# A change to a kernel

A Trainium2 kernel in Tile for eight cores. Each change is traced through the code before it is run; then its result is given, and at the end why.

## The inputs

From the reference program:

~~~python
kernel_name = 'mk_flamingo_gated_d1_seqx_r4_3d3011'
~~~

The reference program's inputs, by name, type and shape, before any split over the cores:

~~~text
x: bfloat16 [4, 512, 512]
ctx_1024: bfloat16 [4, 512, 256]
g_xattn: bfloat16 [1]
g_ffn: bfloat16 [1]
L0_xattn_in_proj_w: bfloat16 [512, 256]
L0_xattn_conv_w: bfloat16 [512, 4]
L0_xattn_conv_b: bfloat16 [512]
L0_xattn_x_proj_w: bfloat16 [48, 512]
L0_xattn_dt_proj_w: bfloat16 [512, 16]
L0_xattn_dt_proj_b: bfloat16 [512]
L0_xattn_A_log: bfloat16 [512, 16]
L0_xattn_D: bfloat16 [512]
L0_ffn_Wr: bfloat16 [32, 512]
L0_ffn_U: bfloat16 [32, 512, 16]
L0_ffn_V: bfloat16 [32, 16, 512]
L0_ffn_attr: bfloat16 [32, 32]
L0_ffn_Wa: bfloat16 [1, 32]
~~~

## The kernel

This version passes the check below. Lines that stand in the diff are not repeated here, as marked.

~~~python
import functools
from types import SimpleNamespace
from concourse import bass, mybir
from concourse.libnrt import (
    TRN2_NUM_CORES_PER_NODE,
    PhysicalAddress,
    get_dma_mask_from_physical,
    logical_to_physical_core_id,
)
from concourse.masks import make_identity
from concourse.kernels.custom_comms.operand import DstId, remote_transfer
F32 = mybir.dt.float32
BF = mybir.dt.bfloat16
ALU = mybir.AluOpType
# ... lines 15 to 24 stand in the diff
    b = ("core_a", "core_b")
    return {
        "x": (b, None, None),
        "ctx_1024": (b, None, None),
        "L0_xattn_dt_proj_w": ("hbm", None),
        "L0_xattn_dt_proj_b": ("hbm",),
        "L0_xattn_A_log": ("hbm", None),
        "L0_xattn_D": ("hbm",),
    }
def _engines(mask, k):
    out, m = 0, 0
    for e in range(16):
        if mask >> e & 1 and m < k:
            out |= 1 << e
            m += 1
    assert m == k, (mask, k)
    return out
@functools.cache
def _plan(node_id_4):
    phys_of = [logical_to_physical_core_id(lg, node_id_4, trn_type="TRN2") for lg in range(NODE)]
    progs = {}
    for lg, ps in enumerate(phys_of):
        base = lg - lg % 8
        rank = lg % 8
        me, mate, root = ps, phys_of[base + (rank ^ 1)], phys_of[base]
        m_mate = get_dma_mask_from_physical(ps, mate)
        e_mate = _engines(m_mate, 8)
        e_self = _engines(get_dma_mask_from_physical(ps, ps) & ~e_mate, 8)
        e_root = _engines(get_dma_mask_from_physical(ps, root), 8)
        progs[ps] = (rank, (me, e_self), (mate, e_mate), (root, e_root))
    return tuple(progs[ph] for ph in range(NODE))
def kernel(tc, ins, outs):
    engines = {mybir.EngineType.PE, mybir.EngineType.Activation, mybir.EngineType.DVE,
               mybir.EngineType.Pool, mybir.EngineType.SP}
    with (
        tc.sbuf_pool(name="const", bufs=1) as cp,
        tc.sbuf_pool(name="work", bufs=6) as wp,
        tc.sbuf_pool(name="small", bufs=2) as sp,
        tc.psum_pool(name="psA", bufs=2) as psA,
        tc.psum_pool(name="psB", bufs=3) as psB,
        tc.psum_pool(name="psY", bufs=1) as psY,
        tc.manual_schedule(engines=engines),
    ):
        _emit(tc, ins, outs[0], cp, wp, sp, psA, psB, psY)
def _emit(tc, ins, out, cp, wp, sp, psA, psB, psY):
    nc = tc.nc
    V, S, G, T, SY = nc.vector, nc.scalar, nc.gpsimd, nc.tensor, nc.sync
    x, ctx = ins["x"], ins["ctx_1024"]
    P = "L0_xattn_"
    n_arms = NODE if _plan(0) == _plan(1) else 4 * NODE
    U32 = mybir.dt.uint32
    def cst(shape, dt, name):
        return cp.tile(shape, dt, name=name)
    def pa(shape, dt=F32):
        return psA.tile(shape, dt, name="pa")
    def pbt(shape, dt=F32):
        return psB.tile(shape, dt, name="pb")
    ctx_s = cst([128, 4, 256], BF, "ctx_s")
    w_s = cst([128, 4, 256], BF, "w_s")
    xp_s = cst([48, 512], BF, "xp_s")
    cw_s = cst([128, 4, 4], BF, "cw_s")
    cb_s = cst([128, 4], BF, "cb_s")
    dtw_s = cst([128, 2, 16], BF, "dtw_s")
    dtb_s = cst([128, 2], BF, "dtb_s")
    al_s = cst([128, 2, 16], BF, "al_s")
    D_s = cst([128, 2], BF, "D_s")
    gx_s = cst([128, 2], BF, "gx_s")
    xz_s = cst([128, 2, 512], BF, "xz_s")
    xr_s = cst([128, NCH, 512], BF, "xr_s")
    U_s = cst([128, 4, 512], BF, "U_s")
    V_s = cst([128, 4, 512], BF, "V_s")
    wr_s = cst([32, 512], BF, "wr_s")
    at_s = cst([32, 32], BF, "at_s")
    wa_s = cst([32, 1], BF, "wa_s")
    scr = nc.dram_tensor("c_rows", [N, L], BF)
    scrB = nc.dram_tensor("b_diag", [128, 4 * 64 * N], BF)
    S.dma_start(out=w_s[:], in_=ins[P + "in_proj_w"][:, :].rearrange("(t p) d -> p t d", p=128))
    SY.dma_start(out=ctx_s[:], in_=ctx[0].rearrange("(t p) d -> p t d", p=128))
    S.dma_start(out=cw_s[:], in_=ins[P + "conv_w"][:, :].rearrange("(t p) k -> p t k", p=128))
    SY.dma_start(out=xp_s[:], in_=ins[P + "x_proj_w"][:, :])
    SY.dma_start(out=dtw_s[:], in_=ins[P + "dt_proj_w"][:, :].rearrange("(t p) k -> p t k", p=128))
    SY.dma_start(out=cb_s[:], in_=ins[P + "conv_b"][:].rearrange("(t p) -> p t", p=128))
    SY.dma_start(out=dtb_s[:], in_=ins[P + "dt_proj_b"][:].rearrange("(t p) -> p t", p=128))
    SY.dma_start(out=al_s[:], in_=ins[P + "A_log"][:, :].rearrange("(t p) k -> p t k", p=128))
    SY.dma_start(out=D_s[:], in_=ins[P + "D"][:].rearrange("(t p) -> p t", p=128))
    warm = cst([128, 512], BF, "warm")
    V.memset(warm[:].bitcast(U32), 0)
    hs = SY.partition_id() % 2
    for t in range(2):
        SY.dma_start(out=xz_s[:, t, :], in_=x[0, bass.ds(hs * 256 + t * 128, 128), :])
    SY.dma_start(out=scrB[:, :].rearrange("p (a f) -> p a f", a=8), in_=warm[:].unsqueeze(1).broadcast_to([128, 8, 512]))
    SY.dma_start(out=wr_s[:], in_=ins["L0_ffn_Wr"][:, :])
# ... lines 117 to 123 stand in the diff
    load_u(0)
    ident = cst([128, 128], BF, "ident")
    make_identity(nc, ident[:])
    G.dma_start(out=gx_s[:, 0:1], in_=ins["g_xattn"][:].unsqueeze(0).broadcast_to([128, 1]))
    G.dma_start(out=gx_s[:, 1:2], in_=ins["g_ffn"][:].unsqueeze(0).broadcast_to([128, 1]))
    S.preload_act_table_set("silu_and_others")
    pw = pbt([128, 512])
    for i in range(7):
        T.matmul(pw[:], warm[:, 0:128], warm[:], start=True, stop=True)
    idS = cst([128, 64], BF, "idS")
    G.tensor_tensor(idS[:], ident[:, 0:64], ident[:, 64:128], ALU.add)
    idN = cst([128, 64, NH], BF, "idN")
    G.tensor_copy(idN[:], idS[:].unsqueeze(2).broadcast_to([128, 64, NH]))
    mhalf = cst([128, 2], F32, "mhalf")
    V.memset(mhalf[:], -0.5)
    mone = cst([128, 1], F32, "mone")
    V.memset(mone[:], -1.0)
    eps = cst([128, 1], F32, "eps")
    V.memset(eps[:], 1e-5)
    ncmean = cst([128, 128], BF, "ncmean")
# ... lines 144 to 152 stand in the diff
    dtT = cst([16, 2, 128], BF, "dtT")
    W2T = cst([128, 4, 256], BF, "W2T")
    cwf = cst([128, 4, 4], F32, "cwf")
    cbf = cst([128, 4], F32, "cbf")
    cdg = cst([128, 4, 4, 128], BF, "cdg")
    dtbf = cst([128, 2], F32, "dtbf")
    Df = cst([128, 2], F32, "Df")
    tg = cst([128, 2], F32, "tg")
    u = cst([128, 4, L], BF, "u")
    uo = cst([128, 2, L], BF, "uo")
    sz = cst([128, 2, L], BF, "sz")
    xd = cst([N, L], BF, "xd")
    BT = cst([128, 4, N], BF, "BT")
    dgB = cst([128, 4, 64, N], BF, "dgB")
    dgH = cst([128, 4, 64, NH], BF, "dgH")
    nA = cst([128, 2, N], F32, "nA")
    delta = cst([128, 2, L], F32, "delta")
    duP = cst([128, 2, 4, 256], BF, "duP")
    G.memset(duP[:].rearrange("p a b c -> p (a b c)").bitcast(U32), 0)
    duT = cst([128, 2, 2, 4, 128], BF, "duT")
# ... lines 173 to 179 stand in the diff
            for d in range(2):
                T.transpose(q[:, d, t * 128:(t + 1) * 128], w_s[:, 2 * eh + t, d * 128:(d + 1) * 128], ident[:])
        V.tensor_copy(wT[:, :, eh * 256:(eh + 1) * 256], q[:])
    for d in range(2):
        q = pbt([128, 512], BF)
        for t in range(4):
            T.transpose(q[:, t * 128:(t + 1) * 128], ctx_s[:, t, d * 128:(d + 1) * 128], ident[:])
        S.copy(ctxT[:, d, :], q[:])
    tr_w(0)
    G.tensor_copy(cwf[:, 1:4], cw_s[:, 1:4])
    V.tensor_copy(cwf[:, 0:1], cw_s[:, 0:1])
    def mk_cdg(e):
        eng = V if e < 1 else G
        for k in range(4):
            eng.tensor_scalar(cdg[:, e, k, :], ident[:], cwf[:, e, k:k + 1], 1.0, ALU.mult, ALU.mult)
    def in_proj(e):
        q = pbt([128, 512])
        for d in range(2):
            T.matmul(q[:], wT[:, d, e * 128:(e + 1) * 128], ctxT[:, d, :], start=d == 0, stop=d == 1)
        if e == 0:
            S.copy(xin[:, e, 3:], q[:])
        else:
            V.tensor_copy(xin[:, e, 3:], q[:])
    def conv(e):
        q = pbt([128, 512])
        for k in range(4):
            T.matmul(q[:], cdg[:, e, k, :], xin[:, e, k:k + L], start=k == 0, stop=k == 3)
        S.activation(u[:, e, :], q[:], AF.Silu, bias=cbf[:, e:e + 1])
    mk_cdg(0)
    in_proj(0)
    tr_w(1)
    G.tensor_copy(cbf[:], cb_s[:])
    in_proj(1)
    mk_cdg(1)
    mk_cdg(2)
    mk_cdg(3)
    G.tensor_copy(dtbf[:], dtb_s[:])
    G.tensor_copy(Df[:], D_s[:])
    q = pa([128, 4, 48], BF)
    for e in range(4):
        T.transpose(q[:, e, :], xp_s[:, e * 128:(e + 1) * 128], ident[0:48, 0:48])
    S.copy(xpT[:], q[:])
    q = pa([16, 2, 128], BF)
    for e in range(2):
        T.transpose(q[:, e, :], dtw_s[:, e, :], ident[:])
    S.copy(dtT[:], q[:])
    st6 = cst([128, 2, 6], F32, "st6")
    mvz = cst([128, 2, 2], F32, "mvz")
    rz = cst([128, 2], F32, "rz")
    nmz = cst([128, 2], F32, "nmz")
    mrz = cst([128, 2], F32, "mrz")
    sg = cst([128, 2, L], BF, "sg")
    def z_stats(t):
        V.bn_stats(st6[:, t, :], xz_s[:, t, :])
        V.bn_aggr(mvz[:, t, :], st6[:, t, :])
    def z_rstd():
        V.tensor_scalar(rz[:], mvz[:, :, 1], 1e-5, None, ALU.add)
        G.tensor_tensor(rz[:], rz[:], mhalf[:], ALU.pow)
        G.tensor_tensor(mrz[:], mvz[:, :, 0], rz[:], ALU.mult)
        G.tensor_scalar(nmz[:], mrz[:], -1.0, 1.0, ALU.mult, ALU.mult)
    def z_silu(t):
        S.activation(sg[:, t, :], xz_s[:, t, :], AF.Silu, scale=rz[:, t:t + 1], bias=nmz[:, t:t + 1])
    def z_scale(t):
        G.tensor_scalar(sz[:, t, :], sg[:, t, :], tg[:, 0:1], 1.0, ALU.mult, ALU.mult)
    z_stats(0)
    z_stats(1)
    z_rstd()
    in_proj(2)
    conv(0)
    in_proj(3)
    for k in range(2):
        q = pa([128, 2, 256])
        for j in range(2):
            T.matmul(q[:, j, :], xp_s[0:16, (2 * k + j) * 128:(2 * k + j + 1) * 128],
                     dtT[:].rearrange("p a b -> p (a b)"), start=True, stop=True)
        V.tensor_copy(W2T[:, 2 * k:2 * k + 2], q[:])
    S.activation(tg[:], gx_s[:], AF.Tanh)
    z_silu(0)
    conv(1)
    for e in range(2):
        G.tensor_scalar(Ddg[:, e, :], ident[:], Df[:, e:e + 1], 1.0, ALU.mult, ALU.mult)
    conv(2)
    z_silu(1)
    conv(3)
    S.preload_act_table_set("natural_log_exp_and_others")
    pd = {}
    H = [slice(0, 256), slice(256, 512)]
    def dt_mm(e):
        pd[e] = pa([128, L])
        for k in range(3):
            T.matmul(pd[e][:], W2T[:, k, e * 128:(e + 1) * 128], u[:, k, :], start=k == 0, stop=False, skip_group_check=True)
    def dt_mm_last(e):
        for c in range(2):
            T.matmul(pd[e][:, H[c]], W2T[:, 3, e * 128:(e + 1) * 128], u[:, 3, H[c]], start=False, stop=True, skip_group_check=True)
    def sp_min(e, sl, eng=V):
        eng.tensor_scalar(mn[:, e, sl], pd[e][:, sl], dtbf[:, e:e + 1], 60.0, ALU.add, ALU.min)
    def sp_act(e, sl):
        S.activation(mn[:, e, sl], mn[:, e, sl], AF.Exp)
        S.activation(mn[:, e, sl], mn[:, e, sl], AF.Ln, bias=1.0)
    def sp_max(e, sl):
        V.scalar_tensor_tensor(delta[:, e, sl], pd[e][:, sl], dtbf[:, e:e + 1], mn[:, e, sl], ALU.add, ALU.max)
    def mk_du(e, c, eng, hr):
        blk = slice(0, 4) if c is None else slice(2 * c, 2 * c + 2)
        sl = slice(0, L) if c is None else H[c]
        eng.tensor_tensor(
            duP[:, e, blk].rearrange("p i (q k) -> p i q k", k=64)[:, :, 0:4:3, :],
            delta[:, e, sl].rearrange("p (i h k) -> p i h k", h=2, k=64),
            u[:, bass.ds(hr * 2 + e, 1), sl].rearrange("p o (i h k) -> p (o i) h k", h=2, k=64), ALU.mult)
    def mk_duT(e, c, eng=None):
        q = pbt([128, 2, 2, 128], BF)
        for i in range(2):
            for h in range(2):
                T.transpose(q[:, h, i, :], duP[:, e, 2 * c + i, h * 128:(h + 1) * 128], ident[:])
        (eng or V.tensor_copy)(duT[:, e, :, 2 * c:2 * c + 2], q[:])
    def mk_dgH(c):
        for lb in range(2 * c, 2 * c + 2):
            V.tensor_tensor(dgH[:, lb], idN[:], BT[:, lb, 0:NH].unsqueeze(1).broadcast_to([128, 64, NH]), ALU.mult)
    def diag(lb, n0, n1):
        return dgH[:, lb, :, n0:n1] if n1 <= NH else dgB[:, lb, :, n0:n1]
    dt_mm(0)
    dt_mm_last(0)
    q = pbt([128, 4, N])
    for lb in range(4):
        for e in range(4):
            T.matmul(q[:, lb, :], u[:, e, lb * 128:(lb + 1) * 128], xpT[:, e, 16:32], start=e == 0, stop=e == 3)
    px16 = pbt([N, L])
    for e in range(4):
        T.matmul(px16[:], xpT[:, e, 32:48], u[:, e, :], start=e == 0, stop=e == 3)
    dt_mm(1)
    dt_mm_last(1)
    sp_min(0, H[0])
    sp_act(0, H[0])
    sp_min(0, H[1])
    V.tensor_copy(BT[:], q[:])
    for hf in range(2):
        SY.dma_start(
            out=bass.AP(tensor=scrB, offset=hf * 64 * 4 * 64 * N, ap=[[4 * 64 * N + N, 64], [64 * N, 4], [1, N]]),
            in_=BT[hf * 64:(hf + 1) * 64])
    mk_dgH(0)
    S.activation(nA[:], al_s[:], AF.Exp)
    G.tensor_scalar(nA[:], nA[:], -1.0, 1.0, ALU.mult, ALU.mult)
    S.copy(xd[:], px16[:])
    sp_act(0, H[1])
    SY.dma_start(out=scr[:, :], in_=xd[:])
    def ld_diag(lb):
        SY.dma_start(out=dgB[:, lb].rearrange("p l n -> p (l n)"), in_=scrB[:, lb * 64 * N:(lb + 1) * 64 * N])
    def ld_c(n0, n1, sl):
        SY.dma_start(out=Cb[:, n0:n1, sl], in_=scr[n0:n1, sl].unsqueeze(0).broadcast_to([128, n1 - n0, sl.stop - sl.start]))
    ld_diag(0)
    ld_diag(1)
    ld_c(0, 4, H[0])
    ld_diag(2)
    ld_diag(3)
    ld_c(0, 4, H[1])
    for n in range(4, N, 4):
        ld_c(n, n + 4, slice(0, L))
    for t in range(1, 4):
        load_u(t)
    sp_max(0, H[0])
    mk_du(0, 0, V, hv)
    mk_dgH(1)
    G.tensor_copy(uo[:], u[:, bass.ds(hg * 2, 2), :])
# ... lines 342 to 446 stand in the diff
            T.transpose(q[:, t, :], wr_s[:, t * 128:(t + 1) * 128], ident[0:32, 0:32])
        S.copy(WrT[:], q[:])
    def set_wrc():
        q = pa([128, 4, 32])
        for t in range(4):
# ... lines 452 to 458 stand in the diff
            um["q"] = pa([128, 512])
        for t in range(2 * k, 2 * k + 2):
            T.matmul(um["q"][:], ncmean[:], U_s[:, t, :], start=t == 0, stop=t == 3)
        if k:
            S.copy(UM[:], um["q"][:])
    def set_uc(t):
        q = pa([128, 512])
        T.matmul(q[:], ident[:], U_s[:, t, :], start=True, stop=False)
        T.matmul(q[:], ident[:], UM[:], start=False, stop=True)
        S.copy(Uc[:, t, :], q[:])
    atT = cst([32, 32], BF, "atT")
    def set_at():
        q = pa([32, 32], BF)
        T.transpose(q[:], at_s[:], ident[0:32, 0:32])
        S.copy(atT[:], q[:])
    def set_aw():
        q = pa([128, 32])
        T.matmul(q[:], wa_s[:].broadcast_to([32, 128]), atT[:], start=True, stop=True)
        S.activation(awb[:], q[:], AF.Exp, scale=-1.0)
        S.activation(awb[:], awb[:], AF.Ln, bias=1.0)
# ... lines 479 to 596 stand in the diff
                h = rank % 2
                ts = []
                for (dst, eng), blk in ((me, h), (mate, 1 - h)):
                    pad = PhysicalAddress.from_phys(dst)
# ... lines 601 to 611 stand in the diff
                for sl, sem in parts:
# ... lines 613 to 627 stand in the diff
        at(2, sp_max, 1, slice(0, 512))
# ... lines 629 to 667 stand in the diff
        exps(0)
        scan(0)
        hcm(0)
        mk_du(0, 1, V, hv)
        b_mm(1)
        exps(1)
        sp_min(1, slice(0, 512))
        mk_duT(0, 1)
        sp_act(1, slice(0, 512))
        b_mm(2)
        exps(2)
# ... lines 679 to 684 stand in the diff
                fn(*a)
            if i + 2 < NU:
                b_mm(i + 2)
            scan(i)
            hcm(i)
            lag = 4 if i < 12 else 3 if i < 20 else 2
# ... lines 691 to 715 stand in the diff
~~~

## The check

Each version is built for the chip and then run in the instruction-level simulator with its race detector on. The run must end, and the outputs must be finite and agree with the reference within bounds. A version can fail by a data race, a semaphore race, a deadlock, NaN or inf, wrong values, a read of memory that it has not written, or a refusal by the build. The simulator fills memory that was never written with NaN and refuses most reads of bytes that still belong to an earlier tile. Tile gives a tile its slot at its first write; tiles of one tag take their slots in the order in which the code first writes them, while other ready work may be reordered; a deadlock over slots is found when the kernel is built. The race detector takes semaphore waits and drains, with what follows from them, as order. Queue order serves between TensorE's matmuls and transposes, except in the row-tile case below; on another engine it does not order a compute instruction's write after an earlier compute instruction's read, whatever the distance. It also counts as data races, when nothing orders them, two engines on one PSUM bank and 32-partition quadrant, reads included; two matmuls from different row tiles of one tiling mode into one bank and quadrant; and two Pool instructions in which different Q7 cores both read or both write the same 16 partitions, the cores being counted from each operand's start partition. A wait on an engine's compute instruction covers its earlier compute instructions. Most reads of SBUF or PSUM bytes last written under another tensor's name are refused, padding included.

## Change 1, to the kernel above

~~~diff
--- before.py
+++ after.py
@@ -15,10 +15,10 @@
 AF = mybir.ActivationFunctionType
 NODE = TRN2_NUM_CORES_PER_NODE
 L = 512
-CH = 256
-NCH = L // CH
-TB = CH // 2
-LB = CH // 128
+NCH = 3
+OFF = (0, 256, 384)
+WID = (256, 128, 128)
+TBS = (128, 64, 64)
 N = 16
 NH = 4
 def input_shard_spec():
@@ -117,7 +117,7 @@
     SY.dma_start(out=at_s[:], in_=ins["L0_ffn_attr"][:, :])
     SY.dma_start(out=wa_s[:], in_=ins["L0_ffn_Wa"][:, :].rearrange("o a -> a o"))
     for c in range(NCH):
-        SY.dma_start(out=xr_s[:, c, :], in_=x[0, bass.ds(hs * TB + c * CH, TB), :])
+        SY.dma_start(out=xr_s[:TBS[c], c, :], in_=x[0, bass.ds(hs * TBS[c] + OFF[c], TBS[c]), :])
     Uv = ins["L0_ffn_U"][:, :, :].rearrange("s (t p) r -> p t s r", p=128)
     def load_u(t):
         SY.dma_start(out=U_s[:, t, :].rearrange("p (s r) -> p s r", r=16), in_=Uv[:, t])
@@ -144,9 +144,15 @@
     V.memset(ncmean[:], -1.0 / 512)
     xin = cst([128, 4, 3 + L], BF, "xin")
     V.memset(xin[:, :, 0:3], 0.0)
+    Wrc = cst([128, 4, 33], BF, "Wrc")
+    V.memset(Wrc[:, :, 32:33], -1.0 / 512)
+    big = cst([128, 1], F32, "big")
+    V.memset(big[:], 3.0e38)
     hv = V.partition_id() % 2
     hg = G.partition_id() % 2
-    Gt = cst([128, 8, NCH, 512], BF, "Gt")
+    Gt0 = cst([128, 8, 512], BF, "Gt0")
+    Gt12 = cst([128, 8, 512], BF, "Gt12")
+    Gt = [Gt0[:], Gt12[0:64], Gt12[64:128]]
     ctxT = cst([128, 2, 512], BF, "ctxT")
     wT = cst([128, 2, 512], BF, "wT")
     xpT = cst([128, 4, 48], BF, "xpT")
@@ -173,7 +179,6 @@
     Cb = cst([128, N, L], BF, "Cb")
     mn = cst([128, 2, L], F32, "mn")
     Ddg = cst([128, 2, 128], BF, "Ddg")
-    hh = cst([128, 2, N, L], BF, "hh")
     def tr_w(eh):
         q = pa([128, 2, 256], BF)
         for t in range(2):
@@ -342,105 +347,142 @@
     for t in range(2):
         z_scale(t)
     SY.dma_start(out=V_s[:], in_=ins["L0_ffn_V"][:, :, :].rearrange("s r h -> (s r) h").rearrange("(t p) h -> p t h", p=128))
-    units = [(0, 0, 0), (0, 2, 0), (0, 0, 1), (0, 2, 1)]
-    units += [(0, n, None) for n in range(4, 12)]
-    units += [(0, 12, 0), (0, 14, 0)]
-    units += [(1, n, 0) for n in range(0, N, 2)]
-    units += [(0, 12, 1), (0, 14, 1)]
-    units += [(1, n, 1) for n in range(0, N, 2)]
+    units = [(0, n, 2, 0, 256) for n in range(0, 8, 2)]
+    units += [(0, n, 1, 0, 384) for n in range(8, N)]
+    units += [(1, n, 2, 0, 256) for n in range(0, N, 2)]
+    units += [(0, n, 4, 256, 384) for n in range(0, 8, 4)]
+    units += [(1, n, 4, 256, 384) for n in range(0, N, 4)]
+    units += [(e, n, 4, 384, 512) for e in range(2) for n in range(0, N, 4)]
     NU = len(units)
     pbs, dAs, hcs = {}, {}, {}
+    a0 = cst([128, 2, 2, N], F32, "a0")
+    a0h = cst([128, 2, 2, N], BF, "a0h")
+    dC = cst([128, 8, 128], F32, "dC")
+    hA = [cst([128, 8, 256], BF, "hA0"), cst([128, N, 256], BF, "hA1")]
+    hD = cst([128, 8, 384], BF, "hD")
+    hC = [[cdg[:].rearrange("p a b c -> p (a b) c"), xin[:].rearrange("p a b -> p (a b)")[:, 0:N * 128].rearrange("p (a b) -> p a b", a=N)],
+          [cst([128, N, 128], BF, f"hC1{k}")[:] for k in range(2)]]
+    def hid(e, n0, n1, lo):
+        if lo:
+            return hC[e][OFF.index(lo) - 1][:, n0:n1, :]
+        if e == 0 and n0 >= 8:
+            return hD[:, n0 - 8:n1 - 8, :]
+        return hA[e][:, n0:n1, :]
+    dH = [cst([128, 2, 8, 128], F32, "dH0"), cst([128, 2, N, 128], F32, "dH1")]
+    def carry_a(e):
+        for k in range(2):
+            S.activation(a0[:, e, k, :], nA[:, e, :], AF.Exp, scale=delta[:, e, OFF[k + 1]:OFF[k + 1] + 1])
+    def carry(e, k, n0, n1):
+        lo = 0 if k == 0 or (e == 0 and n0 >= 8) else OFF[1]
+        V.tensor_tensor(a0h[:, e, k, n0:n1], a0[:, e, k, n0:n1], hid(e, n0, n1, lo)[:, :, OFF[k + 1] - 1 - lo], ALU.mult)
+    def cut_at(e, col):
+        S.copy(delta[:, e, col:col + 1], big[:])
     def b_mm(i):
-        e, n, c = units[i]
+        e, n, cnt, lo, hi = units[i]
+        w = hi - lo
         pbs[i] = q = pbt([128, 512])
-        if c is None:
-            for lb in range(4):
-                for h in range(2):
-                    T.matmul(q[:, lb * 128 + h * 64:lb * 128 + h * 64 + 64], duT[:, e, h, lb, :], diag(lb, n, n + 1).rearrange("p l n -> p (l n)"),
-                             start=True, stop=True)
+        qv = q[:, 0:cnt * w].rearrange("p (j l) -> p j l", j=cnt)
+        for lb in range(lo // 128, hi // 128):
+            for h in range(2):
+                o = lb * 128 - lo + h * 64
+                if cnt == 1:
+                    T.matmul(q[:, o:o + 64], duT[:, e, h, lb, :], diag(lb, n, n + 1).rearrange("p l n -> p (l n)"), start=True, stop=True)
+                else:
+                    T.matmul(qv[:, :, o:o + 64], duT[:, e, h, lb, :], diag(lb, n, n + cnt).rearrange("p l n -> p n l"),
+                             start=True, stop=lo == 0, skip_group_check=True)
+        if lo:
+            T.matmul(qv[:, :, 0], ident[:], a0h[:, e, OFF.index(lo) - 1, n:n + cnt], start=False, stop=True, skip_group_check=True)
+    def exps(i):
+        e, n, cnt, lo, hi = units[i]
+        if lo:
+            return
+        if cnt == 1:
+            dAs[i] = d = wp.tile([128, 512], F32, name="dA", bufs=5)
+            S.activation(d[:, 0:hi], delta[:, e, 0:hi], AF.Exp, scale=nA[:, e, n:n + 1])
         else:
-            qv = q[:].rearrange("p (j l) -> p j l", j=2)
-            for k in range(2):
-                for h in range(2):
-                    T.matmul(qv[:, :, k * 128 + h * 64:k * 128 + h * 64 + 64], duT[:, e, h, 2 * c + k, :],
-                             diag(2 * c + k, n, n + 2).rearrange("p l n -> p n l"), start=True, stop=True)
-    def exps(i):
-        e, n, c = units[i]
-        dAs[i] = d = wp.tile([128, 512], F32, name="dA")
-        if c is None:
-            S.activation(d[:], delta[:, e, :], AF.Exp, scale=nA[:, e, n:n + 1])
+            dAs[i] = d = wp.tile([128, 512], F32, name="dA", bufs=5)
+            for j in range(2):
+                S.activation(d[:, H[j]], delta[:, e, H[0]], AF.Exp, scale=nA[:, e, n + j:n + j + 1])
+    def exps_hi(e, n):
+        S.activation(dH[e][:, :, n, :], delta[:, e, H[1]].rearrange("p (c l) -> p c l", c=2), AF.Exp, scale=nA[:, e, n:n + 1])
+    def exps_c2(n):
+        S.activation(dC[:, n - 8, :], delta[:, 0, OFF[2]:L], AF.Exp, scale=nA[:, 0, n:n + 1])
+    def scan(i):
+        e, n, cnt, lo, hi = units[i]
+        q = pbs.pop(i)
+        w = hi - lo
+        h = hid(e, n, n + cnt, lo).rearrange("p j l -> p (j l)")
+        if lo == 0:
+            d = dAs.pop(i)[:, 0:cnt * w]
+        elif e == 0 and n >= 8:
+            d = dC[:, n - 8:n - 4, :].rearrange("p j l -> p (j l)")
         else:
-            for j in range(2):
-                S.activation(d[:, j * 256:(j + 1) * 256], delta[:, e, H[c]], AF.Exp, scale=nA[:, e, n + j:n + j + 1])
-    def scan(i):
-        e, n, c = units[i]
-        q, d = pbs.pop(i), dAs.pop(i)
-        if c is None:
-            V.tensor_tensor_scan(hh[:, e, n, :], d[:], q[:], 0.0, ALU.mult, ALU.add)
-        else:
-            for j in range(2):
-                init = hh[:, e, n + j, 255:256] if c else 0.0
-                V.tensor_tensor_scan(hh[:, e, n + j, H[c]], d[:, H[j]], q[:, H[j]], init, ALU.mult, ALU.add)
+            d = dH[e][:, OFF.index(lo) - 1, n:n + 4, :].rearrange("p j l -> p (j l)")
+        for sl in H if e == 0 and lo == 0 and cnt == 2 else [slice(0, cnt * w)]:
+            V.tensor_tensor_scan(h[:, sl], d[:, sl], q[:, sl], 0.0, ALU.mult, ALU.add)
     def hcm(i):
-        e, n, c = units[i]
-        hcs[i] = t = wp.tile([128, 512], BF, name="hc", bufs=8)
+        e, n, cnt, lo, hi = units[i]
+        w = hi - lo
+        hcs[i] = t = wp.tile([128, 512], BF, name="hc", bufs=6)
         G = nc.vector if i == NU - 1 else nc.gpsimd
-        if c is None:
-            G.tensor_tensor(t[:], hh[:, e, n, :], Cb[:, n, :], ALU.mult)
-        else:
-            G.tensor_tensor(t[:].rearrange("p (j l) -> p j l", j=2), hh[:, e, n:n + 2, H[c]], Cb[:, n:n + 2, H[c]], ALU.mult)
+        G.tensor_tensor(t[:, 0:cnt * w].rearrange("p (j l) -> p j l", j=cnt), hid(e, n, n + cnt, lo), Cb[:, n:n + cnt, lo:hi], ALU.mult)
     pys = {}
     left = {}
-    for e, n, c in units:
-        for k in ([0, 1] if c is None else [c]):
-            left[(e, k)] = left.get((e, k), 0) + (1 if c is None else 2)
+    def parts(i):
+        e, n, cnt, lo, hi = units[i]
+        return [(e, k) for k in range(NCH) if lo <= OFF[k] < hi]
+    for i in range(NU):
+        for ek in parts(i):
+            left[ek] = left.get(ek, 0) + units[i][2]
+    done_py = []
     def y_begin(e, c):
-        if e == 0:
-            if c == 0:
-                t = psY.tile([128, L], F32, name="py", bufs=2)
-                T.matmul(t[:], Ddg[:, e, :], uo[:, e, :], start=True, stop=False, skip_group_check=True)
-                pys[(0, 0)], pys[(0, 1)] = t[:, H[0]], t[:, H[1]]
-                pys["full"] = t
+        if e == 0 and c < 2:
+            t = psY.tile([128, 384], F32, name="py", bufs=2)
+            T.matmul(t[:], Ddg[:, e, :], uo[:, e, 0:384], start=True, stop=False, skip_group_check=True)
+            pys[(0, 0)], pys[(0, 1)] = t[:, 0:256], t[:, 256:384]
+            pys["both"] = t
         else:
-            t = psY.tile([128, 256], F32, name="py", bufs=2)
-            T.matmul(t[:], Ddg[:, e, :], uo[:, e, H[c]], start=True, stop=False, skip_group_check=True)
+            w = WID[c]
+            t = psY.tile([128, w], F32, name="py", bufs=2)
+            T.matmul(t[:], Ddg[:, e, :], uo[:, e, OFF[c]:OFF[c] + w], start=True, stop=False, skip_group_check=True)
             pys[(e, c)] = t[:]
     def y_mm(i):
-        e, n, c = units[i]
+        e, n, cnt, lo, hi = units[i]
+        w = hi - lo
         t = hcs.pop(i)
-        for k in ([0, 1] if c is None else [c]):
-            if (e, k) not in pys:
-                y_begin(e, k)
-        if c is None:
-            for k in range(2):
-                left[(e, k)] -= 1
-            T.matmul(pys["full"][:], ident[:], t[:], start=False, stop=left[(e, 1)] == 0, skip_group_check=True)
-        else:
-            for j in range(2):
-                left[(e, c)] -= 1
-                T.matmul(pys[(e, c)], ident[:], t[:, H[j]], start=False, stop=left[(e, c)] == 0, skip_group_check=True)
-    y2 = cst([128, NCH, 2, 2, TB], BF, "y2")
-    yr = cst([128, NCH, 4, TB], BF, "yr")
+        ek = parts(i)
+        for k in ek:
+            if k not in pys:
+                y_begin(*k)
+            left[k] -= cnt
+            if left[k] == 0:
+                done_py.append(k)
+        dst = pys["both"][:] if len(ek) == 2 else pys[ek[0]]
+        for j in range(cnt):
+            T.matmul(dst, ident[:], t[:, j * w:(j + 1) * w], start=False, stop=left[ek[0]] == 0 and j == cnt - 1, skip_group_check=True)
+    y2 = [cst([128, 2, 2, TBS[c]], BF, f"y2_{c}") for c in range(NCH)]
+    yr = [cst([128, 4, TBS[c]], BF, f"yr_{c}") for c in range(NCH)]
     o_s = cst([128, NCH, 512], BF, "o_s")
+    yc = mn[:, 0, :]
     def y_cp(c):
         assert left[(0, c)] == 0
-        S.copy(yc[:, H[c]], pys[(0, c)])
+        S.copy(yc[:, OFF[c]:OFF[c] + WID[c]], pys[(0, c)])
     def y_end0(c):
+        sl = slice(OFF[c], OFF[c] + WID[c])
         G.tensor_tensor(
-            y2[:, c, :, 0, :], yc[:, H[c]].rearrange("p (b l) -> p b l", b=2),
-            sz[:, 0, H[c]].rearrange("p (b l) -> p b l", b=2), ALU.mult)
-    yc = cst([128, L], F32, "yc")
+            y2[c][:, :, 0, :], yc[:, sl].rearrange("p (b l) -> p b l", b=2),
+            sz[:, 0, sl].rearrange("p (b l) -> p b l", b=2), ALU.mult)
     def y_end(e, c):
         assert left[(e, c)] == 0
+        sl = slice(OFF[c], OFF[c] + WID[c])
         V.tensor_tensor(
-            y2[:, c, :, e, :], pys[(e, c)].rearrange("p (b l) -> p b l", b=2),
-            sz[:, e, H[c]].rearrange("p (b l) -> p b l", b=2), ALU.mult)
+            y2[c][:, :, e, :], pys[(e, c)].rearrange("p (b l) -> p b l", b=2),
+            sz[:, e, sl].rearrange("p (b l) -> p b l", b=2), ALU.mult)
     WrT = cst([128, 4, 32], BF, "WrT")
-    Wrc = cst([128, 4, 32], BF, "Wrc")
     UM = cst([128, 512], BF, "UM")
     Uc = cst([128, 4, 512], BF, "Uc")
     awb = cst([128, 32], F32, "awb")
-    xrT = cst([128, NCH, 4, TB], BF, "xrT")
+    xrT = cst([128, NCH, 4, 128], BF, "xrT")
     def set_wr():
         q = pa([128, 4, 32], BF)
         for t in range(4):
@@ -452,7 +494,7 @@
             T.matmul(q[:, t, :], ident[:], WrT[:, t, :], start=True, stop=False)
             for k in range(4):
                 T.matmul(q[:, t, :], ncmean[:], WrT[:, k, :], start=False, stop=k == 3)
-        S.copy(Wrc[:], q[:])
+        S.copy(Wrc[:, :, 0:32], q[:])
     um = {}
     def set_um(k):
         if k == 0:
@@ -479,118 +521,123 @@
         S.activation(awb[:], awb[:], AF.Exp, scale=-1.0)
         G.tensor_scalar(awb[:], awb[:], 0.2, 1.0, ALU.mult, ALU.mult)
     def set_xrT(c):
-        q = pa([128, 4, TB], BF)
+        tp = TBS[c]
+        q = pa([128, 4, 128], BF)
         for t in range(4):
-            T.transpose(q[:, t, :], xr_s[:, c, t * 128:(t + 1) * 128], ident[:])
-        S.copy(xrT[:, c], q[:])
+            T.transpose(q[:, t, 0:tp], xr_s[:tp, c, t * 128:(t + 1) * 128], ident[:tp, :tp])
+        S.copy(xrT[:, c, :, 0:tp], q[:, :, 0:tp])
     def ffn(c):
         st = {}
         last = c == NCH - 1
         al = pbt if last else pa
+        tp = TBS[c]
         def s0a():
-            st["ps"] = ps = al([128, 32])
+            st["ps"] = ps = al([128, 33])[:tp]
             for t in range(4):
-                T.matmul(ps[:], xrT[:, c, t, :], Wrc[:, t, :], start=t == 0, stop=False, skip_group_check=True)
+                T.matmul(ps, xrT[:, c, t, 0:tp], Wrc[:, t, :], start=t == 0, stop=False, skip_group_check=True)
         def s0b():
-            st["px"] = px = psY.tile([128, 512], F32, name="px")
-            T.matmul(px[:], ident[:], xr_s[:, c, :], start=True, stop=False, skip_group_check=True)
+            st["px"] = px = psY.tile([128, 512], F32, name="px")[:tp]
+            T.matmul(px, ident[:tp, :tp], xr_s[:tp, c, :], start=True, stop=False, skip_group_check=True)
         def s0c():
             if last:
-                st["ph"] = psY.tile([128, 512], F32, name="py", bufs=2)
+                st["ph"] = psY.tile([128, 512], F32, name="py", bufs=2)[:tp]
             else:
-                st["ph"] = pa([128, 512])
+                st["ph"] = pa([128, 512])[:tp]
             for t in range(4):
-                T.matmul(st["ph"][:], xrT[:, c, t, :], Uc[:, t, :], start=t == 0, stop=False, skip_group_check=True)
+                T.matmul(st["ph"], xrT[:, c, t, 0:tp], Uc[:, t, :], start=t == 0, stop=False, skip_group_check=True)
         def s1():
             px, ps, ph = st["px"], st["ps"], st["ph"]
             for t in range(4):
-                T.matmul(px[:, t * 128:(t + 1) * 128], yr[:, c, t, :], ident[:], start=False, stop=t == 3, skip_group_check=True)
+                T.matmul(ps, yr[c][:, t, :], Wrc[:, t, :], start=False, stop=t == 3, skip_group_check=True)
             for t in range(4):
-                T.matmul(ps[:], yr[:, c, t, :], Wrc[:, t, :], start=False, stop=t == 3, skip_group_check=True)
+                T.matmul(px[:, t * 128:(t + 1) * 128], yr[c][:, t, :], ident[:], start=False, stop=t == 3, skip_group_check=True)
             for t in range(4):
-                T.matmul(ph[:], yr[:, c, t, :], Uc[:, t, :], start=False, stop=t == 3, skip_group_check=True)
+                T.matmul(ph, yr[c][:, t, :], Uc[:, t, :], start=False, stop=t == 3, skip_group_check=True)
+        def tile(shape, dt, name, **kw):
+            return sp.tile([128] + shape, dt, name=name, **kw)[:tp]
         def s2():
-            s6 = sp.tile([128, 6], F32, name="s6")
-            mv = sp.tile([128, 2], F32, name="mv")
-            V.bn_stats(s6[:], st["px"][:])
-            V.bn_aggr(mv[:], s6[:])
-            st["m8"] = m8 = sp.tile([128, 8], F32, name="m8")
-            V.max(m8[:], st["ps"][:])
-            sd = sp.tile([128, 32], F32, name="sd")
-            V.tensor_scalar(sd[:], st["ps"][:], m8[:, 0:1], None, ALU.subtract)
-            st["r"] = r = sp.tile([128, 1], F32, name="r")
-            lv = sp.tile([128, 1], F32, name="lv")
-            S.activation(lv[:], mv[:, 1:2], AF.Ln, bias=eps[:])
-            S.activation(r[:], lv[:], AF.Exp, scale=-0.5)
-            st["ex"] = ex = sp.tile([128, 32], F32, name="ex")
-            st["Z"] = Z = sp.tile([128, 1], F32, name="Z")
-            S.activation(ex[:], sd[:], AF.Exp, scale=r[:], accum_out=Z[:])
-            st["x1"] = x1 = sp.tile([128, 512], F32, name="x1")
-            S.copy(x1[:], st["px"][:])
-            st["rt"] = rt = sp.tile([128, 1], F32, name="rt")
-            G.tensor_scalar(rt[:], r[:], tg[:, 1:2], 1.0, ALU.mult, ALU.mult)
+            nm = tile([1], F32, "nm")
+            S.copy(nm, st["ps"][:, 32:33])
+            st["m8"] = m8 = tile([8], F32, "m8")
+            V.max(m8, st["ps"][:, 0:32])
+            sd = tile([32], F32, "sd")
+            V.tensor_scalar(sd, st["ps"][:, 0:32], m8[:, 0:1], None, ALU.subtract)
+            sq = tile([512], BF, "sq", bufs=1)
+            ssq = tile([1], F32, "ssq")
+            S.activation(sq, st["px"], AF.Square, bias=nm, accum_out=ssq)
+            st["r"] = r = tile([1], F32, "r")
+            lv = tile([1], F32, "lv")
+            S.activation(lv, ssq, AF.Ln, scale=1.0 / 512, bias=eps[:tp])
+            S.activation(r, lv, AF.Exp, scale=-0.5)
+            st["ex"] = ex = tile([32], F32, "ex")
+            st["Z"] = Z = tile([1], F32, "Z")
+            S.activation(ex, sd, AF.Exp, scale=r, accum_out=Z)
+            st["x1"] = x1 = tile([512], F32, "x1")
+            S.copy(x1, st["px"])
+            st["rt"] = rt = tile([1], F32, "rt")
+            G.tensor_scalar(rt, r, tg[:tp, 1:2], 1.0, ALU.mult, ALU.mult)
         def s2b():
-            st["phs"] = phs = sp.tile([128, 512], BF, name="phs", bufs=1)
-            S.copy(phs[:], st["ph"][:])
+            st["phs"] = phs = tile([512], BF, "phs", bufs=1)
+            S.copy(phs, st["ph"])
         def s3():
-            em = sp.tile([128, 32], F32, name="em")
-            sm = sp.tile([128, 1], F32, name="sm")
-            V.scalar_tensor_tensor(em[:], st["ps"][:], st["m8"][:, 1:2], st["ex"][:], ALU.is_ge, ALU.mult, accum_out=sm[:])
-            w = sp.tile([128, 512], BF, name="w")
+            em = tile([32], F32, "em")
+            sm = tile([1], F32, "sm")
+            V.scalar_tensor_tensor(em, st["ps"][:, 0:32], st["m8"][:, 1:2], st["ex"], ALU.is_ge, ALU.mult, accum_out=sm)
+            w = tile([512], BF, "w")
             (V if last else G).tensor_tensor(
-                w[:].rearrange("p (s r) -> p s r", r=16),
-                (st["ph"] if last else st["phs"])[:].rearrange("p (s r) -> p s r", r=16),
-                em[:].unsqueeze(2).broadcast_to([128, 32, 16]), ALU.mult)
-            jk = sp.tile([128, 32], F32, name="jk")
-            ga = sp.tile([128, 1], F32, name="ga")
-            V.scalar_tensor_tensor(jk[:], em[:], 1.0, awb[:], ALU.mult, ALU.mult, accum_out=ga[:])
+                w.rearrange("p (s r) -> p s r", r=16),
+                (st["ph"] if last else st["phs"]).rearrange("p (s r) -> p s r", r=16),
+                em.unsqueeze(2).broadcast_to([tp, 32, 16]), ALU.mult)
+            jk = tile([32], F32, "jk")
+            ga = tile([1], F32, "ga")
+            V.scalar_tensor_tensor(jk, em, 1.0, awb[:tp], ALU.mult, ALU.mult, accum_out=ga)
             st["ga"], st["sm"], st["w"] = ga, sm, w
         def s4():
-            st["q"] = q = pa([128, 4, 128], BF)
+            st["q"] = q = pa([128, 4, 128], BF)[:, :, 0:tp]
             for m in range(4):
-                T.transpose(q[:, m, :], st["w"][:, m * 128:(m + 1) * 128], ident[:])
-            st["wv"] = wv = sp.tile([128, 4, 128], BF, name="wv")
+                T.transpose(q[:, m, :], st["w"][:, m * 128:(m + 1) * 128], ident[:tp, :tp])
+            st["wv"] = wv = sp.tile([128, 4, 128], BF, name="wv")[:, :, 0:tp]
             if not last:
-                S.copy(wv[:], q[:])
+                S.copy(wv, q)
         def k1():
-            st["den"] = den = sp.tile([128, 1], F32, name="den")
-            V.tensor_scalar(den[:], st["Z"][:], 1e-8, st["sm"][:], ALU.mult, ALU.add)
+            st["den"] = den = tile([1], F32, "den")
+            V.tensor_scalar(den, st["Z"], 1e-8, st["sm"], ALU.mult, ALU.add)
         def k2():
-            st["rd"] = rd = sp.tile([128, 1], F32, name="rd")
-            V.reciprocal(rd[:], st["den"][:])
+            st["rd"] = rd = tile([1], F32, "rd")
+            V.reciprocal(rd, st["den"])
         def k3():
             if last:
-                V.tensor_copy(st["wv"][:], st["q"][:])
+                V.tensor_copy(st["wv"], st["q"])
         def k4():
-            st["t2"] = t2 = sp.tile([128, 1], F32, name="t2")
-            V.tensor_scalar(t2[:], st["ga"][:], st["rd"][:], 0.9, ALU.mult, ALU.add)
+            st["t2"] = t2 = tile([1], F32, "t2")
+            V.tensor_scalar(t2, st["ga"], st["rd"], 0.9, ALU.mult, ALU.add)
         def k5():
-            st["k"] = k = sp.tile([128, 1], F32, name="k")
-            V.tensor_scalar(k[:], st["t2"][:], st["rd"][:], st["rt"][:], ALU.mult, ALU.mult)
+            st["k"] = k = tile([1], F32, "k")
+            V.tensor_scalar(k, st["t2"], st["rd"], st["rt"], ALU.mult, ALU.mult)
         def s4b():
             wv = st["wv"]
             st["pv"] = []
             if last:
                 for j in range(2):
-                    pv = pbt([128, 256])
+                    pv = pbt([128, 256])[:tp]
                     for m in range(4):
-                        T.matmul(pv[:], wv[:, m, :], V_s[:, m, H[j]], start=m == 0, stop=m == 3)
+                        T.matmul(pv, wv[:, m, :], V_s[:, m, H[j]], start=m == 0, stop=m == 3)
                     st["pv"].append((pv, H[j]))
             else:
-                pv = pa([128, 512])
+                pv = pa([128, 512])[:tp]
                 for m in range(4):
-                    T.matmul(pv[:], wv[:, m, :], V_s[:, m, :], start=m == 0, stop=m == 3)
+                    T.matmul(pv, wv[:, m, :], V_s[:, m, :], start=m == 0, stop=m == 3)
                 st["pv"].append((pv, slice(0, 512)))
         def s5():
             if last:
                 for pv, sl in st["pv"]:
-                    V.scalar_tensor_tensor(o_s[:, c, sl], pv[:], st["k"][:], st["x1"][:, sl], ALU.mult, ALU.add)
+                    V.scalar_tensor_tensor(o_s[:tp, c, sl], pv, st["k"], st["x1"][:, sl], ALU.mult, ALU.add)
             else:
-                kp = sp.tile([128, 512], F32, name="kp", bufs=1)
-                S.activation(kp[:], st["pv"][0][0][:], AF.Copy, scale=st["k"][:])
-                G.tensor_tensor(o_s[:, c, :], kp[:], st["x1"][:], ALU.add)
+                kp = tile([512], F32, "kp", bufs=1)
+                S.activation(kp, st["pv"][0][0], AF.Copy, scale=st["k"])
+                G.tensor_tensor(o_s[:tp, c, :], kp, st["x1"], ALU.add)
         return SimpleNamespace(**{f.__name__: f for f in (s0a, s0b, s0c, s1, s2, s2b, s3, s4, k1, k2, k3, k4, k5, s4b, s5)})
-    with tc.collective(replica_groups=[list(range(8))], shared_outs=[yr[:], Gt[:]], sems=2 * NCH + 1) as cc:
+    with tc.collective(replica_groups=[list(range(8))], shared_outs=[t[:] for t in yr + [Gt0, Gt12]], sems=2 * NCH + 1) as cc:
         def send(c):
             for arm in tc.SwitchCoreId([mybir.EngineType.Pool], n=n_arms):
                 rank, me, mate, root = _plan(arm.node_id_4 & 1)[arm.pa.phys]
@@ -601,11 +648,12 @@
                     ts.append(remote_transfer(
                         dst_ids=[DstId(rid=pad.rid, pnc=pad.pnc)], dma_engine_mask=eng,
                         remote_sem=cc.sems[c].sem,
-                        src=y2[:, c, blk, :, :], dst=yr[:, c, 2 * h:2 * h + 2, :]))
+                        src=y2[c][:, blk, :, :], dst=yr[c][:, 2 * h:2 * h + 2, :]))
                 cc.remote_dma_fused(ts)
         def recv(c):
-            cc.wait_inc(cc.sems[c], 16, acquire=[yr[:, c]])
+            cc.wait_inc(cc.sems[c], 16, acquire=[yr[c][:]])
         def gather(c, parts):
+            tp = TBS[c]
             for arm in tc.SwitchCoreId([mybir.EngineType.Pool, mybir.EngineType.SP], n=n_arms):
                 rank, me, mate, root = _plan(arm.node_id_4 & 1)[arm.pa.phys]
                 pad = PhysicalAddress.from_phys(root[0])
@@ -613,15 +661,15 @@
                     cc.remote_dma_fused([remote_transfer(
                         dst_ids=[DstId(rid=pad.rid, pnc=pad.pnc)], dma_engine_mask=root[1],
                         remote_sem=cc.sems[sem].sem,
-                        src=o_s[:, c, sl], dst=Gt[:, rank, c, sl])])
+                        src=o_s[:tp, c, sl], dst=Gt[c][:, rank, sl])])
                 if rank == 0:
                     for sl, sem in parts:
-                        cc.wait_inc(cc.sems[sem], 64, acquire=[Gt[:, :, c, sl]])
+                        cc.wait_inc(cc.sems[sem], 64, acquire=[Gt[c][:, :, sl]])
                         for h in range(2):
                             SY.dma_start(
-                                out=out[:, c * CH + h * TB:c * CH + (h + 1) * TB, sl].rearrange("b p f -> p b f"),
-                                in_=Gt[:, h::2, c, sl])
-        f0, f1 = ffn(0), ffn(1)
+                                out=out[:, OFF[c] + h * tp:OFF[c] + (h + 1) * tp, sl].rearrange("b p f -> p b f"),
+                                in_=Gt[c][:, h::2, sl])
+        f0, f1, f2 = ffn(0), ffn(1), ffn(2)
         side = {}
         def at(i, fn, *a):
             side.setdefault(i, []).append((fn, a))
@@ -629,39 +677,67 @@
         at(3, mk_du, 1, None, V, hv)
         at(3, set_wr)
         at(3, set_at)
-        at(4, mk_duT, 1, 0, S.copy)
-        at(5, mk_duT, 1, 1, S.copy)
+        at(5, mk_duT, 1, 0, S.copy)
+        at(6, mk_duT, 1, 1, S.copy)
+        at(4, carry_a, 0)
+        at(4, cut_at, 0, 384)
+        at(7, carry_a, 1)
+        for col in OFF:
+            at(7, cut_at, 1, col)
         at(6, set_wrc)
         at(6, set_aw)
-        at(7, set_xrT, 0)
-        at(8, set_xrT, 1)
+        for c in range(NCH):
+            at(7 + c, set_xrT, c)
         at(10, set_um, 0)
         at(11, set_um, 1)
         for t in range(4):
-            at(16 + t, set_uc, t)
-        at(17, y_cp, 0)
-        at(19, y_end0, 0)
-        at(20, f0.s0a)
-        at(20, f0.s0b)
-        at(21, f0.s0c)
+            at(12 + t, set_uc, t)
+        at(12, cut_at, 0, 256)
+        for n in range(8):
+            at(15 + n // 2, exps_hi, 0, n)
+        for n in range(N):
+            at(18 + n // 3, exps_hi, 1, n)
+        at(18, carry, 0, 0, 0, 8)
+        for n in range(8, N):
+            at(23 + n // 3, exps_c2, n)
+        at(19, carry, 1, 0, 0, 12)
+        at(20, carry, 1, 0, 12, 16)
+        at(22, carry, 0, 1, 0, 8)
+        at(22, carry, 0, 1, 8, 16)
+        at(26, carry, 1, 1, 0, 16)
+        at(19, f0.s0a)
+        at(19, f0.s0b)
+        at(20, f0.s0c)
         at(24, y_end, 1, 0)
         at(24, send, 0)
         at(26, recv, 0)
         at(26, f0.s1)
-        at(26, y_cp, 1)
-        at(27, f0.s2)
-        at(27, y_end0, 1)
-        at(27, f0.s2b)
-        at(28, f0.s3)
-        at(28, f1.s0c)
+        at(26, f0.s2)
+        at(26, f0.s2b)
+        at(27, f0.s3)
         at(28, f0.k1)
-        at(29, f0.s4)
-        at(29, f0.k2)
-        at(30, f0.s4b)
-        at(30, f0.k4)
+        at(28, f0.s4)
+        at(28, f0.k2)
+        at(29, f0.k4)
+        at(29, f0.s4b)
+        at(29, f0.k5)
+        at(30, f0.s5)
+        at(31, gather, 0, [(slice(0, 512), 3)])
+        at(29, y_end, 1, 1)
+        at(29, send, 1)
+        at(30, f1.s0a)
         at(30, f1.s0b)
-        at(31, f0.k5)
-        at(31, f0.s5)
+        at(30, f1.s0c)
+        at(31, recv, 1)
+        at(31, f1.s1)
+        at(31, f1.s2)
+        at(31, f1.s2b)
+        at(32, f2.s0c)
+        at(32, f1.s3)
+        at(33, f1.k1)
+        at(33, f1.s4)
+        at(33, f1.k2)
+        at(33, f2.s0b)
         mk_duT(0, 0)
         sp_max(0, H[1])
         b_mm(0)
@@ -679,6 +755,11 @@
         exps(3)
         done = 0
         for i in range(1, NU):
+            for k in done_py:
+                if k[0] == 0:
+                    y_cp(k[1])
+                    at(i + 1, y_end0, k[1])
+            done_py.clear()
             if i + 3 < NU:
                 exps(i + 3)
             for fn, a in side.get(i, ()):
@@ -691,25 +772,29 @@
             while done <= i - lag:
                 y_mm(done)
                 done += 1
-        f1.s0a()
+        f2.s0a()
+        f1.k4()
+        f1.k5()
         y_mm(NU - 2)
         y_mm(NU - 1)
         keep = pa([128, 512])
         for _ in range(4):
             T.matmul(keep[:], warm[:, 0:128], warm[:], start=True, stop=True)
-        y_end(1, 1)
-        send(1)
-        recv(1)
-        gather(0, [(slice(0, 512), 2)])
-        f1.s1()
-        f1.s2()
-        f1.s3()
-        f1.k1()
-        f1.k2()
-        f1.s4()
-        f1.k3()
-        f1.k4()
-        f1.k5()
+        y_end(1, 2)
+        send(2)
         f1.s4b()
         f1.s5()
-        gather(1, [(H[0], 3), (H[1], 4)])
+        recv(2)
+        gather(1, [(slice(0, 512), 4)])
+        f2.s1()
+        f2.s2()
+        f2.s3()
+        f2.k1()
+        f2.k2()
+        f2.s4()
+        f2.k3()
+        f2.k4()
+        f2.k5()
+        f2.s4b()
+        f2.s5()
+        gather(2, [(H[0], 5), (H[1], 6)])
~~~

### Trace

1. The diff in order.
 - Constants: CH, TB and LB go. NCH=3, OFF (0,256,384), WID (256,128,128) and TBS (128,64,64) come.
 - `xr_s` loads use TBS rows per chunk.
 - `Wrc` grows to 33 columns, `big` is new, and `Gt` becomes Gt0 plus Gt12 with partition halves.
 - `hh` goes. hA, hD and hC (aliasing `cdg` and `xin`), dH, dC, a0 and a0h come.
 - Units become five-tuples. Scans join several n in one instruction, with the decay cut by `big` in `delta`.
 - `yc` aliases `mn[:, 0, :]`; `y2` and `yr` become lists.
 - The ffn works on `[:tp]` slices, and its statistics come from ACT Square.
 - Collective: shared_outs and sems are 2*3+1=7. Schedule and tail are rewritten.

2. Units: 4+8+8+2+4+8=34, so NU=34. Indices are 0-3 (0,n,2,0,256); 4-11 (0,8..15,1,0,384); 12-19 (1,n,2,0,256); 20-21 (0,0/4,4,256,384); 22-25 (1,n,4,256,384); 26-29 e=0 and 30-33 e=1 at 384. Counts for left: (0,0)=8+8=16; (0,1)=8+8=16; (1,0)=16; (1,1)=16; (0,2)=16; (1,2)=16. These agree.

3. Are the decay cuts right? A joined scan needs exp(delta*A)=0 at column 0 of each later segment. `cut_at` writes 3.0e38 into delta; nA is negative, and exp of a large negative or -inf gives 0. For large |A| the product becomes -inf, and the Trainium skill says exp of -inf gives 0. The first scan state is 0.0 times 0. For units 0-3 scans are split over `H`, so delta[0,0] need not be cut. Units 12 to 19 each run one 512-wide scan and rely on cut_at(1,0). The simulator could flag an inf only if it inspected intermediates; scale*in is internal.

4. Is delta cut before every true reader has finished? delta[0,384] is cut at i=4, after carry_a(0), which reads columns 256 and 384. But units 4-11 span 0..384, hence exclude 384 and need column 256 uncut. cut_at(0,256) runs at 12; exps for unit 11 is issued at i=8. mk_du(0,1) reads delta[0,256:512] on V before the loop. Tile tracks that WAR. mk_du(1) is at side 3, before the cuts of e=1 at 7. sp_max(1) is at 2. carry_a(1) is at 7, ahead of the cuts. exps(12) is issued at i=9, after 7. This closes.

5. High decays: exps_hi(0,n) for n 0-7 at 15-18 reads H[1] with columns 256 and 384 cut. It fills dH0 `[128,2,8,128]`. Units 20-21 use OFF.index(256)-1=0, n..n+4: n=0 and 4 written. exps_hi(1,n): n//3 gives 18..23. Unit 22 scans at i=22 and needs n 0-3, at 18-19; unit 25 needs n 12-15, at 22-23. exps_c2: 8//3=2 gives 25, 15//3=5 gives 28. Unit 28 (n=8) needs 8-11: at 25,26,26,26; unit 29 needs 12-15, at 27,27,27,28. Side work at i precedes scan(i), so this closes.

6. Carries: b_mm for i+2 is issued in iteration i after side work. Unit 20's b_mm is at 18 and needs carry(0,0,0,8), at 18. It reads hA0 column 255, written by scans 0-3. Unit 21 at 19 is fine. Units 22-25 b_mm at 20-23: carry(1,0,0,12) at 19 reads hA1 n 0-11 col 255, scans 12-17. carry(1,0,12,16) at 20 reads scans 18 and 19, done. b_mm(25) at 23 closes. Unit 26 at 24: carry(0,1,0,8) at 22 reads hC[0][0] col 127 from scans 20-21; carry(0,1,8,16) reads hD col 383, from 4-11, with lo=0. Units 30-33 at 28: carry(1,1) at 26 reads scans 22-25. Closes.

7. PSUM accumulation for lo>0: each 64-column block has `start=True`, stop=False, then an ident matmul with start=False adds a0h at qv[:, :, 0]. By the Trainium skill's PSUM page, `first_mm` clears the has_written bits of the whole bank and quadrants. Each width-64 matmul clears the bits of the whole bank. For lo=256: lb=2 only, h=0 gives o=0 and h=1 gives o=64. The h=1 matmul with start=True clears the bits that h=0 set. Then the carry matmul at column 0 of each segment finds clear bits and overwrites instead of adding.

8. Is there anything that spares column 0? The two matmuls in order are h=0 (o=0, start) and h=1 (o=64, start), then the carry with start=False. Output is `[128, cnt*128]` fp32 = 4*128*4 = 2048 bytes, one bank, all four quadrants. The columns 0,128,256,384 were written by h=0 only. Their bits are cleared by h=1's start, so the carry replaces b at position 256 and 384 by a0*h, losing the du*B term there. No flag or order interposes; `skip_group_check=True` silences the group check rather than changing the bits.

9. How large is the loss? For every e and n in units 20-33, the input term at l=256 and l=384 vanishes: h there is a*h_prev only. The state after decays from that missing contribution. The error sits in outputs near rows 256 and 384, is finite, and then goes through the gated tanh residual (`z_scale` multiplies by tg) and the routing top-2 of the ffn. A small gate might leave it beneath the bound; the gate value lies in inputs not printed.

10. Remaining: aliases. hC[0] uses `cdg` (4*4*128=2048 = 16*128) and `xin` (4*515=2060, 2048 used); same tensor names, last read by conv, long finished. `yc = mn[:, 0, :]`: sp_act(0) and sp_max readers precede. Same names close.

11. Partition rules: Gt12[64:128] is written by remote transfer from o_s[:64], and out DMA reads 64 partitions. A matmul with K=64 (`ident[:tp,:tp]`, `xr_s[:tp]`) starts at partition 0. In s0b px begins with K=64 and later yr matmuls use K=128 into the same bank: same queue, and both start at row 0. A K=64 matmul could count as a smaller row tile, but both begin at row 0 rather than in two row tiles of one mode.

12. ffn statistics: ps column 32 holds x·(-1/512) over 512 features = -mean; Square(x+nm) accumulates, scaled by 1/512: variance. V.max over 32 columns. Correct.

13. SBUF: hh removed, 2*16*512*2=32768 bytes. Added: hA0 4096, hA1 8192, hD 6144, hC1 2*4096=8192, dC 4096, dH0 8192, dH1 16384: 55296, less dA 2048, hc 2048, yc 2048 and others. Growth is near 20 KiB once `xr_s`, `o_s`, `xrT` and `sq` are counted too; the total is not summed here.

14. Slots: pb has 3. At i=32 f2.s0c takes a py slot; pys (0,2) ended and (1,2) holds the other. f2.s0a takes a pb slot after b_mm(33). px has one slot: f2.s0b at 33 follows f1's reads at 31. sems: indices 0-6 with 7 allocated; closes.

15. Weighing: schedule, cuts and semaphores close on the printed lines. The has_written order in `b_mm` is certain on every schedule: the second 64-column `start=True` clears the bits before the carry, so the carry overwrites. The result would be finite and wrong at columns 256 and 384 of every state. The forecast is wrong values, with the doubt that the gate hides the error beneath the bound.

Verdict before the run: it gives wrong values (chance of passing: 27 in 100).

### Result

The version produced NaN or inf.

~~~text
concourse.bass_interp.WorkerFailure: Worker process crashed during simulation: 1 (exit code 1), 2 (exit code 1), 3 (exit code 1), 4 (exit code 1), 5 (exit code 1), 6 (exit code 1), 7 (exit code 1), 8 (exit code 1)
Worker 1 raised bass_rust.NonfiniteError: dt.float32@delta_213_set+512:[[1024, 128], [1, 256]]_scaled_and_biased has 128 nonfinite elements, 0.390625%
(The other workers' errors are in this exception's `raised`, and on stderr.)
~~~

## Trying a fix

The message names the scaled and biased input of an activation over `delta` from element 512, 256 columns: `delta[:, 1, H[0]]`, read by `exps` for units 12 to 19. Its 128 bad elements of 32768 are one per partition: column 0, which `cut_at(1, 0)` filled at 7, before `exps(12)` at 9. There 3.0e38 times any `nA` below about -1.13 passes fp32's range before Exp. Step 3 foresaw -inf but excused it as internal. The line at fault is `V.memset(big[:], 3.0e38)`; the repair needs a finite product whose Exp is still 0. All cuts share `big`, so one constant mends them. Step 7's separate fault is mended too: the carry must be added before the second half's `start=True` clears the bits.

~~~diff
--- before.py
+++ after.py
@@ -148,5 +148,5 @@
     V.memset(Wrc[:, :, 32:33], -1.0 / 512)
     big = cst([128, 1], F32, "big")
-    V.memset(big[:], 3.0e38)
+    V.memset(big[:], 1.0e30)
     hv = V.partition_id() % 2
     hg = G.partition_id() % 2
@@ -390,7 +390,7 @@
                 else:
                     T.matmul(qv[:, :, o:o + 64], duT[:, e, h, lb, :], diag(lb, n, n + cnt).rearrange("p l n -> p n l"),
-                             start=True, stop=lo == 0, skip_group_check=True)
-        if lo:
-            T.matmul(qv[:, :, 0], ident[:], a0h[:, e, OFF.index(lo) - 1, n:n + cnt], start=False, stop=True, skip_group_check=True)
+                             start=True, stop=lo == 0 or h == 1, skip_group_check=True)
+                if lo and h == 0:
+                    T.matmul(qv[:, :, 0], ident[:], a0h[:, e, OFF.index(lo) - 1, n:n + cnt], start=False, stop=True, skip_group_check=True)
     def exps(i):
         e, n, cnt, lo, hi = units[i]
~~~

With 1.0e30 the product stays finite for any `nA` of magnitude below about 3.4e8, and Exp still returns 0 unless a decay is vanishingly small. The carry now meets the bits its own half set and adds; the second half clears bits but keeps data, and writes other columns. No tile, count or space changes. The remaining risk is a later fault that the early stop hid, in the collective, slots at the tail or an alias. Chance of passing: 77 in 100.

The patched version passed the check.

The pass confirms that the smaller constant removes the infinity; it was not run on a chip. Exp gives 0 either way, but its input is now finite. The carry was reordered in the same run. By the PSUM rule the new order is sound, and it gives up no part of the change. All cuts share `big`, so no printed place is left to mend.

## Why change 1 failed

The deciding rule comes from the message and the check's "NaN or inf": an ACTIVATE's scaled and biased input must itself be finite. Before the change no sentinel was in `delta`; each scan took its start from `init` or from a literal 0.0. The Trainium skill (ScalarE: Activation LUTs) gives 0 for exp of -Inf after the affine, so on a chip the cut would still work and only the checker objects.

The trace in hindsight. Step 3 met the failing line and let it go: "The simulator could flag an inf only if it inspected intermediates; scale*in is internal." That was assumed. The check's outcome for infinities covers those on the way, and one division shows how little room 3.0e38 leaves. The hardware half of that step, exp of -inf gives 0, is sound.

Steps 7 to 9 then ranked another fault first. The rule that step 7 takes from the PSUM page stands, and so does the matmul order that step 15 calls certain. The patched version adds the carry before the second `start=True`, but it changes the constant in the same run, so its pass does not show that the old order would have failed the check. Whether the lost term would exceed the bounds on a chip stays open. Steps 9 and 15 overstate its reach: for e=0 the states n 8 to 15 run from column 0 to 383 in one scan each (units 4 to 11), so they would lose the term at 384 alone. Step 15's forecast of a finite result failed at the first run, which stopped on an infinity.

Step 14 also misplaces a slot: at i=32 `f2.s0c` comes before `y_mm(30)`, which begins (1,2), so (1,2) does not yet hold a `py` slot there. Its conclusion that the slots close is unaffected.

To carry over. When a change plants a huge sentinel in an operand that an ACTIVATE multiplies by a scale, compute the scaled value against the fp32 limit, since the check rejects an infinity before the function even where the function maps it to a finite result.
